# A change to a kernel

A Trainium2 kernel in raw Bass. Each change is traced through the code before it is run; then its result is given, and at the end why.

## The inputs

From the reference program:

~~~python
kernel_name = 'mk_flamingo_gated_d1_seqx_r4_bbd7c3'
~~~

The reference program's inputs, by name, type and shape:

~~~text
x: float32 [8, 256, 256]
ctx_1024: float32 [8, 120, 256]
g_xattn: float32 [1]
g_ffn: float32 [1]
L0_xattn_Wq: float32 [256, 256]
L0_xattn_bq: float32 [256]
L0_xattn_Wk: float32 [256, 256]
L0_xattn_bk: float32 [256]
L0_xattn_Wv: float32 [256, 256]
L0_xattn_bv: float32 [256]
L0_ffn_router_w: float32 [8, 256]
L0_ffn_gate_w: float32 [8, 704, 256]
L0_ffn_up_w: float32 [8, 704, 256]
L0_ffn_down_w: float32 [8, 256, 704]
~~~

## The kernel

This version passes the check below. Parts that the changes do not touch are left out, as marked.

~~~python
from contextlib import ExitStack
import concourse.bass as bass
from concourse import mybir
F32 = mybir.dt.float32
F32R = mybir.dt.float32r
BF16 = mybir.dt.bfloat16
I32 = mybir.dt.int32
U32 = mybir.dt.uint32
ALU = mybir.AluOpType
ACT = mybir.ActivationFunctionType
AX_X = mybir.AxisListType.X
P = 128
B, S, H = 8, 256, 256
K = 120
N = B * S
# ... lines 16 to 21 stand in the diff
HALF = I // 2
GU = C * 2 * I
# ... lines 24 to 30 stand in the diff
BL = (G + P - 1) // P
BLOCK = tuple(min(P, G - P * k) for k in range(BL))
SIZES = (2 * P, 2 * P + 16, G)
FULL = BL - 1
MORE = (N - 1) // G
NP = E + MORE
NT = E * BL
NX = MORE * BL
# ... lines 39 to 44 left out
NORM = H ** -0.5
def flamingo_moe(nc, x, ctxT, g_x, g_f, WqT, WkT, Wv, bv, WrT, Wgu, Wd, WdL, out):
    with ExitStack() as stack:
        def sb(name, shape, dt=F32):
            return stack.enter_context(nc.sbuf_tensor(name, shape, dt))
        def sem(name):
            return stack.enter_context(nc.semaphore(name))
        rows = nc.dram_tensor("x1_rows", (N + 1, H), F32, kind="Internal").ap()
        raw_gu = sb("raw_gu", [P, RAW, GU])
        both = sb("both", [P, C * B * K + CI * H])
        ctx_sb = both[:, 0:C * B * K].rearrange("p (c n) -> p c n", c=C)
        raw_d = both[:, C * B * K - CI * H:].rearrange("p (r c n) -> p r c n", r=2, c=CI)
        wgu = sb("wgu", [P, SPLIT * 2 * C * ROW + LAST], F32R)
        wd = sb("wd", [P, SPLIT, CI, 2, H], F32R)
        xhT = sb("xhT", [P, 2, 2, C, G], F32R)
        wqT = sb("wqT", [P, C, H + 1])
        wrT = sb("wrT", [P, C, E])
# ... lines 62 to 67 stand in the diff
        ones_b = sb("ones_b", [P, P], BF16)
# ... lines 69 to 92 stand in the diff
        slot = sb("slot", [P, NTOK])
        base = sb("base", [P, NTOK])
# ... lines 95 to 102 left out
        expert_x = sb("expert_x", [P, MORE], I32)
# ... lines 104 to 124 stand in the diff
                size *= d
            names = " ".join("abc"[:len(dims)])
            view = room[:, start:start + size]
            if len(dims) > 1:
                view = view.rearrange(f"p ({names}) -> p {names}", **dict(zip("abc", dims)))
            return view, start + size
# ... lines 131 to 139 left out
        def raw_of(j, c):
            return raw_gu[:, j % RAW, 2 * I * c:2 * I * (c + 1)].rearrange("p (o s n) -> p s o n", o=2, s=2)
        def start_of(j, w_part, c):
            return ((j % SPLIT * 2 + w_part) * C + c) * ROW
        def halves(j, w_part, c):
            start = start_of(j, w_part, c)
            both_sides = wgu[:, start:start + 2 * SIDE].rearrange("p (s i) -> p s i", s=2)
            return both_sides[:, :, 0:I].rearrange("p s (o n) -> p s o n", o=2)
        def tails(j, w_part):
            start = start_of(j, w_part, 0)
            return wgu[:, start:start + C * ROW].rearrange("p (c n) -> p c n", c=C)[:, :, I:SIDE]
        def raw_tails(j):
            return raw_gu[:, j % RAW].rearrange("p (c n) -> p c n", c=C)[:, :, 2 * I - LAST:2 * I]
        def weights(j, w_part, c, i, kind):
            first = start_of(j, w_part, c) + (SIDE * kind + P * i if i < CI - 1 else I - LAST)
# ... lines 155 to 173 stand in the diff
        slot_h, _ = part(free_a[:, at:at + NTOK // 2].bitcast(BF16), 0, NTOK)
        at += NTOK // 2
        apart, at = part(free_a, at, THIRD, P)
        tabf, at = part(free_a, at, NT)
        tab2, at = part(free_a, at, NT)
        free_r = raw_gu[:, 0, :]
        iota_x, _ = part(free_r[:, 0:NX * NTOK // 2].bitcast(BF16), 0, NX, NTOK)
        at = NX * NTOK // 2
        past, at = part(free_r, at, NTOK, MORE)
        turns, at = part(free_r, at, NTOK)
        own, at = part(free_r, at, NTOK, E)
        place, at = part(free_r, at, NTOK)
        away, at = part(free_r, at, NTOK)
        far, at = part(free_r, at, NTOK)
        far_h, _ = part(free_r[:, at:at + NTOK // 2].bitcast(BF16), 0, NTOK)
        at += NTOK // 2
        rsel_x, _ = part(free_r[:, at:at + NTOK * 3 * NX].bitcast(BF16), 0, 6, NX, NTOK)
        at += NTOK * 3 * NX
        tabx, at = part(free_r, at, 2, NX)
        iota_k, at = part(free_r, at, MORE, 1)
        done, at = part(free_r, at, MORE, E)
        ends, at = part(free_r, at, 3, E)
        ex_f, at = part(free_r, at, MORE)
# ... lines 197 to 206 left out
        ps = stack.enter_context(nc.psum_tensor("ps", [P, 8, 512], F32))
        d_x = [sem(f"d_x{i}") for i in range(B)]
        d_wv, d_bv, d_wr, d_g = sem("d_wv"), sem("d_bv"), sem("d_wr"), sem("d_g")
        d_ctx = [sem("d_ctx0"), sem("d_ctx1")]
        d_wq = [sem(f"d_wq{c}") for c in range(C)]
        d_gu, d_d = [sem(f"d_gu{j}") for j in range(E + RAW)], [sem(f"d_d{j}") for j in range(E + RAW)]
        a_hg, a_hd = sem("a_hg"), sem("a_hd")
        p_lg, p_ld = sem("p_lg"), sem("p_ld")
        k_pool = sem("k_pool")
        a_tg, t_tg = sem("a_tg"), sem("t_tg")
        t_mt, a_neg, a_mt, a_wqbk = sem("t_mt"), sem("a_neg"), sem("a_mt"), sem("a_wqbk")
        t_v, v_v = sem("t_v"), sem("v_v")
        t_a, a_a = sem("t_a"), sem("a_a")
# ... lines 220 to 239 stand in the diff
        d_more_in, d_more_out = sem("d_more_in"), sem("d_more_out")
# ... lines 241 to 248 left out
        def room_d(j):
            return 1 if j < SPLIT else (j + 1) % 2
# ... lines 251 to 322 left out
        ALL = slice(0, NTOK)
        OWN = 3
# ... lines 325 to 330 stand in the diff
            def ap(t, c):
                return t.rearrange("(c p) n -> p c n", c=c)
            for c in range(C):
# ... lines 334 to 354 stand in the diff
                    sp.dma_start(place[start:start + LAST, CI - 1, :], tail).then_inc(d_d[load_of(j)[0]], 16)
# ... lines 356 to 365 left out
            sp.wait_ge(v_used, 1)
            sizes = [count(sp, j) for j in range(E)]
# ... lines 368 to 374 stand in the diff
                load_d(j, Wd[one].rearrange("o p n -> (o p) n"), WdL[one].rearrange("o p n -> (o p) n"))
            surplus(sp, "sp", run)
            def sent(r):
                def both_of(first):
                    third(sp, "sp", sizes[r + SEATS], lambda: sp.wait_ge(d_scat[r], 16 * (first + BL)),
                          lambda: sp.wait_ge(d_scat[r], 16 * (first + FULL)))
                if r + SEATS < E:
                    third(sp, "sp", sizes[r], lambda: both_of(BL), lambda: both_of(FULL))
                else:
                    third(sp, "sp", sizes[r], lambda: sp.wait_ge(d_scat[r], 16 * BL),
                          lambda: sp.wait_ge(d_scat[r], 16 * FULL))
# ... lines 386 to 388 left out
        def _(pool):
# ... lines 390 to 396 left out
            for make in kinds:
                make().then_inc(k_pool, 1)
            fl = dict(allow_small_or_imprecise_dtypes=True)
            pool.wait_ge(k_pool, 5)
            pool.affine_select(out=ident[:], in_=ident[:], compare_op=ALU.not_equal, fill=1.0, base=0,
                               pattern=[[-1, P]], channel_multiplier=1).then_inc(k_pool, 1)
            pool.affine_select(out=tri[:], in_=tri[:], compare_op=ALU.is_gt, fill=0.0, base=0,
# ... lines 404 to 414 stand in the diff
                    pool.tensor_tensor(lo[where], raw[where], hi[where].bitcast(F32), ALU.subtract)
                if c == C - 1:
                    pool.tensor_tensor(tails(j, 1), raw_tails(j), tails(j, 0).bitcast(F32), ALU.subtract).then_inc(p_lg, 1)
            def low_gu(j, pieces):
# ... lines 419 to 425 stand in the diff
                    ins = pool.tensor_tensor(wd[:, j % SPLIT, some, 1, :], raw[:, some, :],
                                             wd[:, j % SPLIT, some, 0, :].bitcast(F32), ALU.subtract)
                ins.then_inc(p_ld, 1)
            linked = [0]
            def link(ins):
# ... lines 431 to 441 stand in the diff
            link(newton(pool, link, mv2[:, :, 0], rs2[:, 0, :], rs2[:, 1, :], ALL))
            link(pool.tensor_copy(r3[:, 0], rs2[:]))
            link(pool.tensor_tensor(rem[:, 1], rs2[:], r3[:, 0], ALU.subtract))
# ... lines 445 to 454 stand in the diff
            pool.wait_ge(v_tab, 1)
# ... lines 456 to 494 left out
            sizes = []
# ... lines 496 to 501 stand in the diff
            low_d(SPLIT - 1, 1)
# ... lines 503 to 532 left out
        def _(act):
# ... lines 534 to 536 left out
            act.dma_start(xin[:, TB:2 * TB, :], x[1].rearrange("(t p) h -> p t h", p=P)).then_inc(d_x[1], 16)
            cv = ctxT.rearrange("(c p) n -> p c n", c=C)
            for n in range(2):
# ... lines 540 to 546 stand in the diff
                act.activation(MT[:, m, H - 1:H], ps[:, 4 + m, H:H + 1], ACT.Copy)
                act.wait_ge(a_neg, m + 1)
# ... lines 549 to 555 stand in the diff
                    t = TB * i + k
                    ins = act.activation(xn[:, i % 2, k, 0:H - 1], xin[:, t, 0:H - 1], ACT.Identity,
                                         scale=rs1[:, t:t + 1], bias=nm1[:, t:t + 1])
                ins.then_inc(a_xn, 1)
# ... lines 560 to 567 stand in the diff
                    act.wait_ge(t_s, i)
# ... lines 569 to 591 stand in the diff
                c = part * C // parts
                some = slice(None) if parts == C else slice(part % 2, part % 2 + 1)
                high(raw_of(j, c)[:, some], halves(j, 0, c)[:, some])
                if part == parts - 1:
                    high(raw_tails(j), tails(j, 0)).then_inc(a_hg, 1)
            def high_d(j, part, parts):
                size = CI // parts
                some = slice(size * part, size * (part + 1))
# ... lines 600 to 615 stand in the diff
            scored(1)
            turned1(0)
# ... lines 618 to 644 stand in the diff
            for t in range(THIRD):
# ... lines 646 to 652 stand in the diff
                if j and k == FULL:
# ... lines 654 to 663 left out
                act.activation(xh[0:BLOCK[k], k, :], seat(j, k), ACT.Identity,
                               scale=moment(j, k, 0), bias=moment(j, k, 1)).then_inc(a_xh if k < FULL else a_xh3, 1)
# ... lines 666 to 760 left out
        def _(pe):
# ... lines 762 to 771 left out
            def score_weights(q):
                n, m = q // 2, q % 2
                pe.wait_ge(d_ctx[n], 16)
                for c in range(C):
                    if q == 0:
                        pe.wait_ge(a_mt, c + 1)
                    last = pe.matmul(ps[:, A_BANK[q], 0:480], MT[:, c, P * m:P * m + P], ctx_sb[:, c, 480 * n:480 * n + 480],
# ... lines 779 to 794 stand in the diff
                    for c in range(C):
                        last = pe.transpose(ps[:, 0, S * c + P * k:S * c + P * k + P],
                                            xn[:, i % 2, k, P * c:P * c + P], ident[:])
                last.then_inc(t_t1, 1)
# ... lines 799 to 855 stand in the diff
# ... lines 856 to 859 left out
            def spread_gates():
                pe.wait_ge(d_g, 32)
# ... lines 862 to 882 stand in the diff
                    scores(i + 1)
# ... lines 884 to 899 stand in the diff
            for t in range(NTOK):
                last = pe.matmul(ps[:, 0, E * (t + 1):E * (NTOK + 1)].rearrange("p (t e) -> p t e", e=E), ones_b[:],
# ... lines 902 to 913 stand in the diff
# ... lines 914 to 1028 left out
        def _(dve):
            chained = [0]
            def link(ins):
# ... lines 1032 to 1048 stand in the diff
                    for k in range(TB):
                        ins = dve.bn_stats(st1[:, TB * b + k, :], xin[:, TB * b + k, :])
                return ins
# ... lines 1052 to 1055 left out
            def scales(t, chain):
                link(guess(dve, link, mv1[:, t, 1], t))
                newton_fused(dve, chain, mv1[:, t, 0], rs1[:, t], nm1[:, t], t).then_inc(v_st1, 1)
# ... lines 1059 to 1061 left out
            dve.tensor_tensor(wqx[:, :, 0:H - 1], wqT[:, :, 0:H - 1], wqT[:, :, H - 1:H].to_broadcast([P, C, H - 1]),
                              ALU.subtract).then_inc(v_wqx, 1)
            dve.tensor_copy(wqx[:, :, H - 1:H], wqT[:, :, H:H + 1]).then_inc(v_wqx, 1)
            link(measured(0, 2))
            link(moments(FIRST))
# ... lines 1067 to 1107 stand in the diff
                ins.then_inc(v_chain, 1)
                steps[0] += 1
                step = steps[0]
                if step == 5:
                    minima(0)
                else:
                    t = TB * (OWN + 1) + step - 1 - (step > 5)
                    dve.wait_ge(d_x[t // TB], 16)
# ... lines 1116 to 1161 stand in the diff
            link(dve.tensor_reduce(slot[:], rk[:], AX_X, ALU.add))
            link(dve.tensor_tensor(slot_i[:, 0, :], slot[:], base[:], ALU.add))
            dve.tensor_scalar(slot_i[:, 1, :], slot_i[:, 0, :], P - 1, None, ALU.bitwise_and)
            link(dve.tensor_scalar(slot_i[:, 2, :], slot_i[:, 0, :], 7, None, ALU.logical_shift_right))
# ... lines 1166 to 1172 stand in the diff
            dims = [P, NT, NTOK]
            link(dve.tensor_tensor(ohhi[:], iota_hi, slot_h[:].unsqueeze(1).to_broadcast(dims), ALU.is_equal))
            dve.tensor_tensor(uv[:, 0], ohhi[:], iota_t[:].to_broadcast(dims), ALU.mult)
            dve.tensor_scalar(uv[:, 1], ohhi[:], iota_p[:, 0:1], None, ALU.mult).then_inc(v_lo, 1)
# ... lines 1177 to 1246 left out
            for par in range(2):
                dve.wait_ge(d_row[par], 16 * (B // 2))
# ... lines 1249 to 1254 left out
                sizes.append(count(dve, j + 2))
# ... lines 1256 to 1262 stand in the diff
                link(dve.tensor_tensor_scan(ends[:, 0, :], cnt[:, 1, :], ends[:, 1, :], 0.0, ALU.add, ALU.add))
# ... lines 1264 to 1335 left out
~~~

## The check

Each version is built for the chip and then run in the instruction-level simulator with its race detector on. The run must end, and the outputs must be finite and agree with the reference within bounds. A version can fail by a data race, a semaphore race, a deadlock, NaN or inf, wrong values, a read of memory that it has not written, or a refusal by the build. The simulator fills memory that was never written with NaN and refuses most reads of bytes that still belong to an earlier tile.

## Change 1, to the kernel above

~~~diff
--- before.py
+++ after.py
@@ -16,6 +16,10 @@
 E, I = 8, 704
 C = H // P
 TB = S // P
+KB = K + 1
+W = H + E
+SLOTS = 4
+HAND_GU, HAND_D = 1, 2
 NTOK = N // P
 CI = (I + P - 1) // P
 LAST = I - (CI - 1) * P
@@ -24,7 +28,6 @@
 SIDE = I + LAST
 ROW = SIDE + I
 SPLIT = 3
-SHARE = 2
 THIRD = 4
 RAW = 2
 G = 336
@@ -62,6 +65,7 @@
         gates = sb("gates", [P, 2])
         tg = sb("tg", [P, 2])
         tgn = sb("tgn", [P, 1])
+        wrl = sb("wrl", [P, E])
         wrc = sb("wrc", [P, C, E])
         ident = sb("ident", [P, P])
         tri = sb("tri", [P, P], BF16)
@@ -69,24 +73,22 @@
         iota_p = sb("iota_p", [P, 1])
         iota_lo = sb("iota_lo", [P, P], BF16)
         iota_t = sb("iota_t", [P, 1, NTOK], BF16)
-        iota_e = sb("iota_e", [P, 1, E])
+        iota_w = sb("iota_w", [P, 1, E])
         bounds = sb("bounds", [P, 1, MORE])
         MT = sb("MT", [P, C, H])
         negc = sb("negc", [P, C])
         wqbk = sb("wqbk", [P, C])
-        A = sb("A", [P, C, B * K])
-        V = sb("V", [P, B, H])
+        A = sb("A", [P, C, B, K + E])
+        V_all = sb("V_all", [P, B * H])
         xin = sb("xin", [P, NTOK, H])
         mv1 = sb("mv1", [P, NTOK, 2])
         rs1 = sb("rs1", [P, NTOK])
         nm1 = sb("nm1", [P, NTOK])
         nwt = sb("nwt", [P, 4, NTOK])
         negmax = sb("negmax", [P, NTOK])
-        ssum = sb("ssum", [P, NTOK])
         rsum = sb("rsum", [P, NTOK])
         mv2 = sb("mv2", [P, NTOK, 2])
         rs2 = sb("rs2", [P, 2, NTOK])
-        pick = sb("pick", [P, NTOK])
         oh = sb("oh", [P, NTOK + 1, E], BF16)
         cnt = sb("cnt", [P, 4, E])
         over = sb("over", [P, 1])
@@ -104,21 +106,18 @@
         with ExitStack() as early:
             def sb_early(name, shape):
                 return early.enter_context(nc.sbuf_tensor(name, shape, F32))
-            wkT = sb_early("wkT", [P, C, H + 1])
-            wv = sb_early("wv", [P, C, H])
-            bvb = sb_early("bvb", [P, H])
+            wv = sb_early("wv", [P, C, W])
+            bvb = sb_early("bvb", [P, W])
             st1 = sb_early("st1", [P, NTOK, 6])
             xn = sb_early("xn", [P, 2, TB, H])
             xnT = sb_early("xnT", [P, C, S])
-            pT = sb_early("pT", [K, S])
+            pT = sb_early("pT", [KB, S])
             x1 = sb_early("x1", [P, 2, TB, H])
         hT = sb("hT", [P, PARTS, G], F32R)
         st2 = st1
-        bvt = bvb
-        x1T = wkT[:, :, 0:H]
         wqx = xnT
         free_x = xin[:].rearrange("p t h -> p (t h)")
-        free_a = A[:].rearrange("p c n -> p (c n)")
+        free_a = A[:].rearrange("p c b n -> p (c b n)")
         def part(room, start, *dims):
             size = 1
             for d in dims:
@@ -155,19 +154,27 @@
             return wgu[:, first:first + P]
         ohhi, ohlo, uv = sorting(NT)
         ohhi_x, ohlo_x, uv_x = sorting(NX)
-        free_v = V[:].rearrange("p b h -> p (b h)")
-        rsel, _ = part(free_v[:, 0:NTOK * 3 * NT].bitcast(BF16), 0, 6, NT, NTOK)
-        sg, _ = part(free_v, NTOK * 3 * NT, 2, G)
-        mean_w = V[:, B - 1, 0:P]
+        V, at = part(V_all, 0, SLOTS, W)
+        prob, at = part(V_all, at, 2 * TB, KB)
+        sr, at = part(V_all, at, NTOK, E)
+        vr, at = part(V_all, at, NTOK, E)
+        mean_w, at = part(V_all, at, P)
+        rsel, _ = part(V_all[:, 0:NTOK * 3 * NT].bitcast(BF16), 0, 6, NT, NTOK)
+        sg, _ = part(V_all, NTOK * 3 * NT, 2, G)
         free_m = MT[:].rearrange("p c n -> p (c n)")
-        top8, at = part(free_m, 0, NTOK, 8)
-        idx8, _ = part(free_m[:, at:at + NTOK * 8].bitcast(U32), 0, NTOK, 8)
-        iota_hi, _ = part(free_m[:, at + NTOK * 8:at + NTOK * 8 + NT * NTOK // 2].bitcast(BF16), 0, NT, NTOK)
+        lg, at = part(free_m, 0, NTOK, E)
+        top, at = part(free_m, at, NTOK, E)
+        scale, at = part(free_m, at, NTOK)
+        best, at = part(free_m, at, NTOK)
+        first, at = part(free_m, at, NTOK)
+        iota_hi, _ = part(free_m[:, at:at + NT * NTOK // 2].bitcast(BF16), 0, NT, NTOK)
+        early_w = raw_gu[:, 1, :]
+        wkT, at = part(early_w, 0, C, H + 1)
+        wvT, at = part(early_w, at, C, H + P)
         free_q = wqT[:].rearrange("p c n -> p (c n)")
         rk, at = part(free_q, 0, NTOK, E)
         rem, at = part(free_q, at, 2, 2, NTOK)
         beyond, at = part(free_q, at, E, MORE)
-        prob, at = part(free_q, at, TB, K)
         xg, at = part(free_x, 0, SEATS * BL, H)
         xh, at = part(free_a, 0, BL, H)
         slot_f, at = part(free_a, at, NTOK)
@@ -220,20 +227,20 @@
         v_wqx, t_wqbk = sem("v_wqx"), sem("t_wqbk")
         v_chain, v_quiet = sem("v_chain"), sem("v_quiet")
         v_st1, v_guess1, p_st1 = sem("v_st1"), sem("v_guess1"), sem("p_st1")
-        a_xn, v_xn, t_t1, a_xnT = sem("a_xn"), sem("v_xn"), sem("t_t1"), sem("a_xnT")
+        a_xn, t_t1, a_xnT = sem("a_xn"), sem("t_t1"), sem("a_xnT")
         t_s, v_max, a_exp = sem("t_s"), sem("v_max"), sem("a_exp")
         t_t2, a_pT, t_pv = sem("t_t2"), sem("a_pT"), sem("t_pv")
         v_x1, v_aggr = sem("v_x1"), sem("v_aggr")
         d_row = [sem("d_row0"), sem("d_row1")]
         d_zrow = sem("d_zrow")
-        t_t3, a_x1T = sem("t_t3"), sem("a_x1T")
-        t_wr, v_wrc = sem("t_wr"), sem("v_wrc")
+        t_wr, v_wrc, v_ax = sem("t_wr"), sem("v_wrc"), sem("v_ax")
+        t_wvt, a_wvt, t_u, a_u, p_vb = sem("t_wvt"), sem("a_wvt"), sem("t_u"), sem("a_u"), sem("p_vb")
+        v_sr, v_vr = sem("v_sr"), sem("v_vr")
         p_chain = sem("p_chain")
         v_guess, p_r3 = sem("v_guess"), sem("p_r3")
-        v_slot, p_lo, a_lo, a_off = sem("v_slot"), sem("p_lo"), sem("a_lo"), sem("a_off")
+        v_slot, a_lo, a_off = sem("v_slot"), sem("a_lo"), sem("a_off")
         v_rsel, t_stat, v_stat = sem("v_rsel"), sem("t_stat"), sem("v_stat")
         v_sort = sem("v_sort")
-        t_lg, v_oh = sem("t_lg"), sem("v_oh")
         t_rk, v_lo, t_tab, v_tab = sem("t_rk"), sem("v_lo"), sem("t_tab"), sem("v_tab")
         d_gath = [[sem(f"d_gath{r}_{k}") for k in range(FULL)] for r in range(SEATS)]
         d_rest = [sem(f"d_rest{r}") for r in range(SEATS)]
@@ -325,6 +332,8 @@
         FIRST, HERE = slice(0, 2 * TB), slice(2 * TB, TB * (OWN + 1))
         AWAY = slice(TB * (OWN + 1), NTOK)
         A_BANK = (0, 1, 4, 5)
+        def scores_of(i):
+            return ps[:, 2 + 5 * (i % 2), 0:TB * (K + E)].rearrange("p (t k) -> p t k", k=K + E)
         block = stack.enter_context(nc.Block())
         @block.sync
         def _(sp):
@@ -334,21 +343,28 @@
                 sp.dma_start(wkT[:, c, :], WkT[P * c:P * c + P, :]).then_inc(d_wq[c], 16)
             xv = x.rearrange("b (t p) h -> b p t h", p=P)
             sp.dma_start(xin[:, 0:TB, :], xv[0]).then_inc(d_x[0], 16)
-            sp.dma_start(wv[:], ap(Wv, C)).then_inc(d_wv, 16)
+            sp.dma_start(wv[:, :, 0:H], ap(Wv, C)).then_inc(d_wv, 16)
             for b in range(2, B):
                 sp.dma_start(xin[:, TB * b:TB * b + TB, :], xv[b]).then_inc(d_x[b], 16)
-            sp.dma_start(wrT[:], ap(WrT, C)).then_inc(d_wr, 16)
+                if b == 2:
+                    sp.dma_start(wrT[:], ap(WrT, C)).then_inc(d_wr, 16)
+                    sp.dma_start(wrl[:], WrT[H - 1:H, :].to_broadcast([P, E])).then_inc(d_wr, 16)
             def load_gu(j, of):
                 if j >= RAW:
-                    sp.wait_ge(a_hg, j - RAW + 1)
+                    if j - RAW >= HAND_GU:
+                        sp.wait_ge(a_hg, j - RAW + 1 - HAND_GU)
                     sp.wait_ge(p_lg, j - RAW + 1)
+                elif j == 1:
+                    sp.wait_ge(t_u, 2)
                 sp.dma_start(raw_gu[:, j % RAW], of).then_inc(d_gu[load_of(j)[0]], 16)
             def load_d(j, of, tail):
                 if j == SPLIT:
                     sp.wait_ge(a_xhT, 1)
                 elif j:
-                    sp.wait_ge(a_hd, j if j < SPLIT else j - 1)
-                    sp.wait_ge(p_ld, j if j < SPLIT else j - 1)
+                    before = j if j < SPLIT else j - 1
+                    if before > HAND_D:
+                        sp.wait_ge(a_hd, before - HAND_D)
+                    sp.wait_ge(p_ld, before)
                 place = raw_d[:, room_d(j)]
                 sp.dma_start(place[:, 0:CI - 1].rearrange("p c n -> p (c n)"), of).then_inc(d_d[load_of(j)[0]], 16)
                 for start in (0, LAST):
@@ -368,7 +384,7 @@
             def run(j):
                 if j == E:
                     sp.wait_ge(v_where, 2)
-                sp.wait_ge(a_hg, j - RAW + 1)
+                sp.wait_ge(a_hg, j - RAW + 1 - HAND_GU)
                 e = sp.value_load(expert_x[0:1, j - E:j - E + 1], min_val=0, max_val=E - 1)
                 one = bass.ds(e, 1)
                 load_gu(j, Wgu[one].rearrange("o p n -> (o p) n"))
@@ -404,11 +420,12 @@
                                pattern=[[1, P]], channel_multiplier=-1).then_inc(k_pool, 1)
             pool.iota(iota_p[:], pattern=[[0, 1]], base=0, channel_multiplier=1, **fl).then_inc(k_pool, 1)
             pool.iota(iota_lo[:], pattern=[[1, P]], base=0, channel_multiplier=0, **fl).then_inc(k_pool, 1)
-            pool.iota(iota_e[:].rearrange("p a b -> p (a b)"), pattern=[[1, E]], base=0, channel_multiplier=0, **fl).then_inc(k_pool, 1)
+            pool.iota(iota_w[:].rearrange("p a b -> p (a b)"), pattern=[[-1, E]], base=E, channel_multiplier=0, **fl).then_inc(k_pool, 1)
             pool.iota(iota_t[:].rearrange("p a b -> p (a b)"), pattern=[[1, NTOK]], base=-NTOK, channel_multiplier=0, **fl).then_inc(k_pool, 1)
             pool.iota(bounds[:].rearrange("p a b -> p (a b)"), pattern=[[G, MORE]], base=G, channel_multiplier=0, **fl).then_inc(k_pool, 1)
             def low_gu_chunk(j, c, pieces):
-                pool.wait_ge(a_hg, j + 1)
+                if j >= HAND_GU:
+                    pool.wait_ge(a_hg, j + 1 - HAND_GU)
                 raw, hi, lo = raw_of(j, c), halves(j, 0, c), halves(j, 1, c)
                 for n in range(pieces):
                     where = (slice(None), n // 2, n % 2) if pieces > 1 else slice(None)
@@ -419,7 +436,8 @@
                 for c in range(C):
                     low_gu_chunk(j, c, pieces)
             def low_d(j, pieces):
-                pool.wait_ge(a_hd, j + 1)
+                if j >= HAND_D:
+                    pool.wait_ge(a_hd, j + 1 - HAND_D)
                 raw = raw_d[:, room_d(j)]
                 for c in range(0, CI, CI // pieces):
                     some = slice(c, c + CI // pieces)
@@ -431,11 +449,26 @@
                 linked[0] += 1
                 ins.then_inc(p_chain, 1)
                 pool.wait_ge(p_chain, linked[0])
+            pool.wait_ge(d_bv, 16)
+            pool.wait_ge(a_tg, 2)
+            pool.wait_ge(a_u, 2)
+            pool.tensor_scalar(V[96:P], bvb[96:P].unsqueeze(1).to_broadcast([P - 96, SLOTS, W]), tgn[96:P, 0:1], None,
+                               ALU.mult).then_inc(p_vb, 1)
             pool.wait_ge(v_guess1, 1)
             newton(pool, link, mv1[:, AWAY, 0], rs1[:, AWAY], nm1[:, AWAY], AWAY).then_inc(p_st1, 1)
-            for e in range(SPLIT - 1):
+            def own_d(e):
+                pool.wait_ge(d_d[e], 48)
+                link(pool.tensor_copy(wd[:, e % SPLIT, :, 0, :], raw_d[:, room_d(e)]))
                 low_d(e, 3)
+            def own_gu(e):
+                pool.wait_ge(d_gu[e], 16)
+                for c in range(C):
+                    pool.tensor_copy(halves(e, 0, c), raw_of(e, c))
+                link(pool.tensor_copy(tails(e, 0), raw_tails(e)))
                 low_gu(e, 4)
+            own_d(0)
+            own_gu(0)
+            own_d(1)
             pool.wait_ge(t_a, 4)
             pool.iota(iota_hi.rearrange("p (e k) t -> p e k t", e=E), pattern=[[NTOK, E], [1, BL], [0, NTOK]], base=0, channel_multiplier=0, **fl).then_inc(k_pool, 1)
             pool.wait_ge(v_guess, 1)
@@ -445,10 +478,6 @@
             link(pool.tensor_copy(r3[:, 1], rem[:, 1]))
             link(pool.tensor_tensor(rem[:, 0], rem[:, 1], r3[:, 1], ALU.subtract))
             pool.tensor_copy(r3[:, 2], rem[:, 0]).then_inc(p_r3, 1)
-            pool.wait_ge(v_slot, 1)
-            for t in range(NTOK - SHARE, NTOK):
-                ins = pool.tensor_scalar(ohlo[:, t, :], iota_lo[:], slot_f[:, t:t + 1], None, ALU.is_equal)
-            ins.then_inc(p_lo, 1)
             for par in range(2):
                 pool.wait_ge(d_row[par], 16 * (B // 2))
             pool.wait_ge(d_zrow, 16)
@@ -496,6 +525,7 @@
             for j in range(AHEAD):
                 gather_full(j)
                 gather_rest(j)
+            low_gu(1, 1)
             low_gu_chunk(SPLIT - 1, 0, 1)
             low_gu_chunk(SPLIT - 1, 1, 1)
             gather_full(AHEAD)
@@ -540,7 +570,7 @@
                 act.dma_start(ctx_sb[:, :, 480 * n:480 * n + 480], cv[:, :, 480 * n:480 * n + 480]).then_inc(d_ctx[n], 16)
             act.dma_start(gates[0:1, 0:1], g_x).then_inc(d_g, 16)
             act.dma_start(gates[0:1, 1:2], g_f).then_inc(d_g, 16)
-            act.dma_start(bvb[:], bv.to_broadcast([P, H])).then_inc(d_bv, 16)
+            act.dma_start(bvb[:, 0:H], bv.to_broadcast([P, H])).then_inc(d_bv, 16)
             for m in range(C):
                 act.wait_ge(t_mt, m + 1)
                 act.activation(negc[:, m:m + 1], ps[:, 4 + m, H - 1:H], ACT.Copy, scale=-1.0).then_inc(a_neg, 1)
@@ -549,7 +579,10 @@
                 act.activation(MT[:, m, 0:H - 1], ps[:, 4 + m, 0:H - 1], ACT.Identity,
                                bias=negc[:, m:m + 1]).then_inc(a_mt, 1)
             def norm1(i):
-                act.wait_ge(v_st1, 1 if i < 2 else 2)
+                if i <= OWN:
+                    act.wait_ge(v_st1, 1 if i < 2 else 2)
+                else:
+                    act.wait_ge(p_st1, 1)
                 if i >= 2:
                     act.wait_ge(t_t1, i - 1)
                 for k in range(TB):
@@ -560,8 +593,8 @@
             def scored(q):
                 n, m = q // 2, q % 2
                 act.wait_ge(t_a, q + 1)
-                act.activation(A[:, m, 480 * n:480 * n + 480], ps[:, A_BANK[q], 0:480], ACT.Identity, scale=-1.0,
-                               bias=wqbk[:, m:m + 1]).then_inc(a_a, 1)
+                act.activation(A[:, m, 4 * n:4 * n + 4, 0:K], ps[:, A_BANK[q], 0:480].rearrange("p (b k) -> p b k", k=K), ACT.Identity,
+                               scale=-1.0, bias=wqbk[:, m:m + 1]).then_inc(a_a, 1)
             def turned1(i):
                 act.wait_ge(t_t1, i + 1)
                 if i:
@@ -569,23 +602,25 @@
                 act.activation(xnT[:].rearrange("p c s -> p (c s)"), ps[:, 0, :], ACT.Copy).then_inc(a_xnT, 1)
             def exps(i):
                 act.wait_ge(v_max, i + 1)
-                if i:
-                    act.wait_ge(t_t2, i)
+                if i >= 2:
+                    act.wait_ge(t_t2, i - 1)
+                    act.wait_ge(v_x1, i - 1)
                 for k in range(TB):
-                    t = TB * i + k
-                    ins = act.activation(prob[:, k, :], ps[:, 2 + 5 * (i % 2), K * k:K * k + K], ACT.Exp, scale=-1.0,
-                                         bias=negmax[:, t:t + 1], accum_out=ssum[:, t:t + 1])
+                    t, at = TB * i + k, TB * (i % 2) + k
+                    ins = act.activation(prob[:, at, 0:K], scores_of(i)[:, k, 0:K], ACT.Exp, scale=-1.0,
+                                         bias=negmax[:, t:t + 1], accum_out=prob[:, at, K:KB])
                 ins.then_inc(a_exp, 1)
             def turned2(i):
                 act.wait_ge(t_t2, i + 1)
                 if i:
                     act.wait_ge(t_pv, i)
-                act.activation(pT[:], ps[0:K, 3, 0:S], ACT.Copy).then_inc(a_pT, 1)
-            def turned3(i):
-                act.wait_ge(t_t3, i + 1)
-                if i:
-                    act.wait_ge(t_lg, i)
-                act.activation(x1T, ps[:, 1, :].rearrange("p (c s) -> p c s", c=C), ACT.Copy).then_inc(a_x1T, 1)
+                act.activation(pT[:], ps[0:KB, 3, 0:S], ACT.Copy).then_inc(a_pT, 1)
+            def turned_wv(c):
+                act.wait_ge(t_wvt, c + 1)
+                act.activation(wvT[:, c, 0:H], ps[:, 2 + c, 0:H], ACT.Copy).then_inc(a_wvt, 1)
+            def turned_bv():
+                act.wait_ge(t_wvt, C + 1)
+                act.activation(wvT[:, :, H:H + P], ps[:, 3, 0:C * P].rearrange("p (c n) -> p c n", c=C), ACT.Copy).then_inc(a_wvt, 1)
             def high(src, dst):
                 return act.activation(dst, src, ACT.Copy)
             def high_gu(j, part, parts):
@@ -600,16 +635,14 @@
                 last = high(raw_d[:, room_d(j), some, :], wd[:, j % SPLIT, some, 0, :])
                 if part == parts - 1:
                     last.then_inc(a_hd, 1)
-            def split_first(step):
-                e, kind = step // 3, step % 3
-                if kind == 0:
-                    act.wait_ge(d_d[e], 48)
-                    high_d(e, 0, 1)
-                else:
-                    act.wait_ge(d_gu[e], 16)
-                    high_gu(e, kind - 1, 2)
+            def split_first_gu(e):
+                act.wait_ge(d_gu[e], 16)
+                for part in range(2):
+                    high_gu(e, part, 2)
             act.wait_ge(t_wqbk, 1)
             act.activation(wqbk[:], ps[:, 6, 0:C], ACT.Copy, scale=-1.0).then_inc(a_wqbk, 1)
+            for c in range(C):
+                turned_wv(c)
             norm1(0)
             act.wait_ge(a_wqbk, 1)
             scored(0)
@@ -618,27 +651,33 @@
             norm1(1)
             act.wait_ge(t_tg, 1)
             act.activation(tg[:], ps[:, 7, 0:2], ACT.Tanh, scale=float(H)).then_inc(a_tg, 1)
+            act.wait_ge(a_tg, 1)
+            act.activation(tgn[:], tg[:, 0:1], ACT.Copy, scale=NORM).then_inc(a_tg, 1)
+            turned_bv()
             exps(0)
             turned1(1)
+            act.wait_ge(t_u, 1)
+            act.activation(wv[:, :, H:W], ps[:, 7, 16:16 + C * E].rearrange("p (c e) -> p c e", c=C), ACT.Copy).then_inc(a_u, 1)
             scored(2)
             norm1(2)
+            act.wait_ge(t_u, 2)
+            act.activation(bvb[:, H:W], ps[:, 7, 32:32 + E], ACT.Copy).then_inc(a_u, 1)
             scored(3)
             for i in range(B):
                 turned2(i)
-                if i + 2 < B:
-                    turned1(i + 2)
                 if i:
                     act.wait_ge(v_x1, i)
                     act.dma_start(rv[i - 1], x1[:, (i - 1) % 2]).then_inc(d_row[(i - 1) % 2], 16)
-                    turned3(i - 1)
+                if i + 3 < B:
+                    norm1(i + 3)
                 if i + 1 < B:
                     exps(i + 1)
-                    split_first(i)
+                if i + 2 < B:
+                    turned1(i + 2)
+            split_first_gu(1)
             act.wait_ge(v_x1, B)
             act.dma_start(rv[B - 1], x1[:, (B - 1) % 2]).then_inc(d_row[(B - 1) % 2], 16)
             act.dma_start(rows[N:N + 1, :], x1[0:1, (B - 1) % 2, 0, :]).then_inc(d_zrow, 16)
-            turned3(B - 1)
-            split_first(B - 1)
             act.wait_ge(v_slot, 1)
             for t in range(THIRD):
                 act.activation(apart[:, t, :], iota_lo[:], ACT.Abs, scale=-1.0, bias=slot_f[:, t:t + 1]).then_inc(a_off, 1)
@@ -646,7 +685,9 @@
                 act.wait_ge(a_off, t + 1)
                 ins = act.activation(ohlo[:, t, :], apart[:, t, :], ACT.Relu, scale=-1.0, bias=1.0)
             ins.then_inc(a_lo, 1)
-            split_first(B)
+            act.wait_ge(d_d[SPLIT - 1], 48)
+            high_d(SPLIT - 1, 0, 1)
+            split_first_gu(SPLIT - 1)
             def gathered(j, k):
                 if j and k == 0:
                     act.wait_ge(t_tx, j)
@@ -779,16 +820,37 @@
                                      start=(c == 0), stop=(c == C - 1))
                 last.then_inc(t_a, 1)
             def router_mean():
-                pe.wait_ge(d_wr, 16)
-                pe.wait_ge(a_a, 4)
+                pe.wait_ge(d_wr, 32)
+                pe.wait_ge(k_pool, 5)
                 for c in range(C):
-                    last = pe.matmul(ps[:, 5, 0:E], mean_w, wrT[:, c, :], start=(c == 0), stop=(c == C - 1))
+                    last = pe.matmul(ps[:, 6, 8:8 + E], mean_w, wrT[:, c, :], start=(c == 0), stop=(c == C - 1))
                 last.then_inc(t_wr, 1)
+            def turn_wv():
+                pe.wait_ge(d_wv, 16)
+                pe.wait_ge(k_pool, 6)
+                for c in range(C):
+                    for m in range(C):
+                        last = pe.transpose(ps[:, 2 + c, P * m:P * m + P], wv[:, m, P * c:P * c + P], ident[:])
+                    last.then_inc(t_wvt, 1)
+            def turn_bv():
+                pe.wait_ge(d_bv, 16)
+                pe.wait_ge(a_wvt, C)
+                for c in range(C):
+                    last = pe.transpose(ps[:, 3, P * c:P * c + P], bvb[:, P * c:P * c + P], ident[:])
+                last.then_inc(t_wvt, 1)
+            def router_values(m):
+                if m == 0:
+                    pe.wait_ge(v_wrc, 1)
+                    pe.wait_ge(a_wvt, C)
+                elif m == C:
+                    pe.wait_ge(a_wvt, C + 1)
+                for c in range(C):
+                    last = pe.matmul(ps[:, 7, 16 + E * m:16 + E * m + E], wvT[:, c, P * m:P * m + P], wrc[:, c, :],
+                                     start=(c == 0), stop=(c == C - 1))
+                if m:
+                    last.then_inc(t_u, 1)
             def turn1(i):
-                if i < OWN:
-                    pe.wait_ge(a_xn, i + 1)
-                else:
-                    pe.wait_ge(v_xn, i + 1 - OWN)
+                pe.wait_ge(a_xn, i + 1)
                 if i:
                     pe.wait_ge(a_xnT, i)
                 for k in range(TB):
@@ -799,57 +861,49 @@
             def context(i):
                 if i:
                     pe.wait_ge(v_v, i)
+                else:
+                    pe.wait_ge(a_u, 1)
+                    pe.wait_ge(v_wrc, 1)
                 for c in range(C):
-                    last = pe.matmul(ps[0:K, 6, 0:H], ctx_sb[:, c, K * i:K * i + K], wv[:, c, :],
+                    last = pe.matmul(ps[0:K, 6, 0:W], ctx_sb[:, c, K * i:K * i + K], wv[:, c, :],
                                      start=(c == 0), stop=(c == C - 1))
                 last.then_inc(t_v, 1)
             def scores(i):
                 pe.wait_ge(a_xnT, i + 1)
-                if i >= 2:
+                if i == 0:
+                    pe.wait_ge(a_wvt, 1)
+                    pe.wait_ge(v_ax, 1)
+                elif i == 1:
+                    pe.wait_ge(a_tg, 1)
+                    pe.wait_ge(a_u, 2)
+                else:
                     pe.wait_ge(a_exp, i - 1)
-                bank = 2 + 5 * (i % 2)
+                    pe.wait_ge(v_sr, i - 1)
                 for k in range(TB):
                     for c in range(C):
-                        last = pe.matmul(ps[:, bank, K * k:K * k + K], xnT[:, c, P * k:P * k + P],
-                                         A[:, c, K * i:K * i + K], start=(c == 0), stop=(c == C - 1))
+                        last = pe.matmul(scores_of(i)[:, k, :], xnT[:, c, P * k:P * k + P],
+                                         A[:, c, i, :], start=(c == 0), stop=(c == C - 1))
                 last.then_inc(t_s, 1)
             def turn2(i):
                 pe.wait_ge(a_exp, i + 1)
                 if i:
                     pe.wait_ge(a_pT, i)
+                else:
+                    pe.wait_ge(a_wvt, C + 1)
                 for k in range(TB):
-                    last = pe.transpose(ps[0:K, 3, P * k:P * k + P], prob[:, k, :], ident[:])
+                    last = pe.transpose(ps[0:KB, 3, P * k:P * k + P], prob[:, TB * (i % 2) + k, :], ident[:])
                 last.then_inc(t_t2, 1)
             def values(i):
                 pe.wait_ge(a_pT, i + 1)
                 pe.wait_ge(v_v, i + 1)
                 if i:
-                    pe.wait_ge(v_x1, i)
-                else:
-                    pe.wait_ge(a_a, 3)
+                    pe.wait_ge(v_vr, i)
+                else:
+                    pe.wait_ge(a_a, 4)
                 for k in range(TB):
-                    last = pe.matmul(ps[:, 4, H * k:H * k + H], pT[:, P * k:P * k + P], V[0:K, i, :],
+                    last = pe.matmul(ps[:, 4 + k, 0:W], pT[:, P * k:P * k + P], V[0:KB, i % SLOTS, :],
                                      start=True, stop=True)
                 last.then_inc(t_pv, 1)
-            def turn3(i):
-                pe.wait_ge(v_x1, i + 1)
-                if i:
-                    pe.wait_ge(a_x1T, i)
-                for k in range(TB):
-                    for c in range(C):
-                        last = pe.transpose(ps[:, 1, S * c + P * k:S * c + P * k + P],
-                                            x1[:, i % 2, k, P * c:P * c + P], ident[:])
-                last.then_inc(t_t3, 1)
-            def logits(i):
-                pe.wait_ge(a_x1T, i + 1)
-                pe.wait_ge(v_wrc, 1)
-                if i:
-                    pe.wait_ge(v_oh, i)
-                for k in range(TB):
-                    for c in range(C):
-                        last = pe.matmul(ps[:, 5, E * k:E * k + E], x1T[:, c, P * k:P * k + P], wrc[:, c, :],
-                                         start=(c == 0), stop=(c == C - 1))
-                last.then_inc(t_lg, 1)
             def query_bias():
                 pe.wait_ge(v_wqx, 2)
                 for m in range(C):
@@ -862,21 +916,26 @@
                 pe.wait_ge(k_pool, 5)
                 pe.matmul(ps[:, 7, 0:2], mean_w[0:1, :], gates[0:1, :], start=True, stop=True).then_inc(t_tg, 1)
             query_bias()
-            for _ in range(7):
+            for _ in range(5):
                 pe.matmul(ps[:, 7, 0:2 * H], quiet[:, 0:P], quiet[:], start=True, stop=True)
+            turn_wv()
             score_weights(0)
             score_weights(1)
+            router_mean()
             pe.wait_ge(k_pool, 12)
             pe.wait_ge(a_a, 1)
             turn1(0)
-            pe.wait_ge(d_wv, 16)
-            context(0)
             spread_gates()
             pe.wait_ge(a_a, 2)
             scores(0)
+            turn_bv()
             turn1(1)
+            for m in range(C):
+                router_values(m)
             score_weights(2)
+            router_values(C)
             score_weights(3)
+            context(0)
             for i in range(B):
                 turn2(i)
                 if i + 1 < B:
@@ -884,16 +943,12 @@
                 if i + 2 < B:
                     turn1(i + 2)
                 values(i)
-                if i:
-                    turn3(i - 1)
                 if i + 1 < B:
                     context(i + 1)
-                if i:
-                    logits(i - 1)
-                else:
-                    router_mean()
-            turn3(B - 1)
-            logits(B - 1)
+            def spin(n):
+                for _ in range(n):
+                    pe.matmul(ps[:, 1, 0:P], ones_b[:], tri[:], start=True, stop=True)
+            spin(28)
             pe.wait_ge(v_sort, 1)
             pe.matmul(ps[:, 0, 0:(NTOK + 1) * E], tri[:], oh[:].rearrange("p t e -> p (t e)"), start=True, stop=False,
                       skip_group_check=True)
@@ -902,12 +957,8 @@
                                  oh[:, t:t + 1, :].to_broadcast([P, NTOK - t, E]), start=False, stop=(t == NTOK - 1),
                                  skip_group_check=True)
             last.then_inc(t_rk, 1)
-            def spin(n):
-                for _ in range(n):
-                    pe.matmul(ps[:, 1, 0:P], ones_b[:], tri[:], start=True, stop=True)
             spin(52)
             pe.wait_ge(v_lo, 1)
-            pe.wait_ge(p_lo, 1)
             pe.wait_ge(a_lo, 1)
             for t in range(NTOK):
                 last = pe.matmul(ps[:, 2, 0:2 * NT], ohlo[:, t, :], uv[:, :, :, t].rearrange("p a n -> p (a n)"),
@@ -1032,17 +1083,6 @@
                 chained[0] += 1
                 ins.then_inc(v_chain, 1)
                 dve.wait_ge(v_chain, chained[0])
-            def norm1(i):
-                if i > OWN:
-                    dve.wait_ge(p_st1, 1)
-                else:
-                    dve.wait_ge(v_st1, 2)
-                dve.wait_ge(t_t1, i - 1)
-                for k in range(TB):
-                    t = TB * i + k
-                    ins = dve.tensor_scalar(xn[:, i % 2, k, 0:H - 1], xin[:, t, 0:H - 1], rs1[:, t:t + 1], nm1[:, t:t + 1],
-                                            ALU.mult, ALU.add)
-                ins.then_inc(v_xn, 1)
             def measured(lo, hi):
                 for b in range(lo, hi):
                     dve.wait_ge(d_x[b], 16)
@@ -1067,41 +1107,39 @@
             scales(FIRST, link)
             def context(i):
                 dve.wait_ge(t_v, i + 1)
-                dve.scalar_tensor_tensor(out=V[0:K, i, :], in0=ps[0:K, 6, 0:H], scalar=tgn[0:K, 0:1], in1=bvt[0:K, :],
-                                         op0=ALU.mult, op1=ALU.add).then_inc(v_v, 1)
+                dve.tensor_scalar(V[0:K, i % SLOTS, :], ps[0:K, 6, 0:W], tgn[0:K, 0:1], None, ALU.mult).then_inc(v_v, 1)
             def minima(i):
                 dve.wait_ge(t_s, i + 1)
-                dve.tensor_reduce(negmax[:, TB * i:TB * i + TB], ps[:, 2 + 5 * (i % 2), 0:TB * K].rearrange("p (t k) -> p t k", k=K),
-                                  AX_X, ALU.min).then_inc(v_max, 1)
+                dve.tensor_reduce(negmax[:, TB * i:TB * i + TB], scores_of(i)[:, :, 0:K], AX_X, ALU.min).then_inc(v_max, 1)
+                dve.tensor_copy(sr[:, TB * i:TB * i + TB, :], scores_of(i)[:, :, K:K + E]).then_inc(v_sr, 1)
+            def sums(i):
+                dve.wait_ge(a_exp, i + 1)
+                at = TB * (i % 2)
+                link(dve.reciprocal(rsum[:, TB * i:TB * i + TB].unsqueeze(2), prob[:, at:at + TB, K:KB]))
             def residual(i):
-                dve.wait_ge(a_exp, i + 1)
-                link(dve.reciprocal(rsum[:, TB * i:TB * i + TB], ssum[:, TB * i:TB * i + TB]))
                 dve.wait_ge(t_pv, i + 1)
                 if i >= 2:
                     dve.wait_ge(d_row[i % 2], 16 * (i // 2))
-                    dve.wait_ge(t_t3, i - 1)
                 for k in range(TB):
                     t = TB * i + k
-                    ins = dve.scalar_tensor_tensor(out=x1[:, i % 2, k, :], in0=ps[:, 4, H * k:H * k + H],
+                    ins = dve.scalar_tensor_tensor(out=x1[:, i % 2, k, :], in0=ps[:, 4 + k, 0:H],
                                                    scalar=rsum[:, t:t + 1], in1=xin[:, t, :],
                                                    op0=ALU.mult, op1=ALU.add)
                 ins.then_inc(v_x1, 1)
-            def statistics(i):
-                dve.wait_ge(v_x1, i + 1)
-                for k in range(TB):
-                    ins = dve.bn_stats(st2[:, TB * i + k, :], x1[:, i % 2, k, :])
-                link(ins)
+            def statistics(i, k):
+                dve.bn_stats(st2[:, TB * i + k, :], x1[:, i % 2, k, :]).then_inc(v_chain, 1)
+                chained[0] += 1
+            def moments2(i):
+                dve.wait_ge(v_chain, chained[0])
                 for k in range(TB):
                     ins = dve.bn_aggr(mv2[:, TB * i + k, :], st2[:, TB * i + k, :])
                 ins.then_inc(v_aggr, 1)
-            def route(i):
-                dve.wait_ge(t_lg, i + 1)
-                for k in range(TB):
-                    ins = dve.max(top8[:, TB * i + k, :], ps[:, 5, E * k:E * k + E])
-                link(ins)
-                for k in range(TB):
-                    ins = dve.max_index(idx8[:, TB * i + k, :], top8[:, TB * i + k, :], ps[:, 5, E * k:E * k + E])
-                ins.then_inc(v_oh, 1)
+            def router_part(i):
+                dve.tensor_copy(vr[:, TB * i:TB * i + TB, :], ps[:, 4:4 + TB, H:W]).then_inc(v_vr, 1)
+            def logits(t, values):
+                dims = [P, t.stop - t.start, E]
+                link(dve.tensor_tensor(lg[:, t], values, scale[:, t].unsqueeze(2).to_broadcast(dims), ALU.mult))
+                link(dve.tensor_tensor(lg[:, t], lg[:, t], sr[:, t], ALU.add))
             steps = [0]
             def link_across(ins):
                 chained[0] += 1
@@ -1116,46 +1154,60 @@
                     dve.bn_stats(st1[:, t, :], xin[:, t, :])
                 dve.wait_ge(v_chain, chained[0])
             dve.memset(oh[:, NTOK, :], 0.0)
-            link(measured(2, OWN + 1))
+            measured(2, 3)
+            dve.wait_ge(d_wr, 32)
+            dims = [P, C, B, E]
+            dve.tensor_tensor(A[:, :, :, K:K + E], wrT[:].unsqueeze(2).to_broadcast(dims),
+                              wrl[:].unsqueeze(1).unsqueeze(1).to_broadcast(dims), ALU.subtract).then_inc(v_ax, 1)
+            link(measured(3, OWN + 1))
             link(moments(HERE))
+            dve.wait_ge(t_wr, 1)
+            for c in range(C):
+                ins = dve.tensor_tensor(wrc[:, c, :], wrT[:, c, :], ps[:, 6, 8:8 + E], ALU.subtract)
+            ins.then_inc(v_wrc, 1)
             scales(HERE, link_across)
             dve.wait_ge(v_st1, 2)
             link(moments(AWAY))
             guess(dve, link, mv1[:, AWAY, 1], AWAY).then_inc(v_guess1, 1)
-            dve.wait_ge(a_tg, 1)
-            link(dve.tensor_scalar(tgn[:], tg[:, 0:1], NORM, None, ALU.mult))
-            dve.wait_ge(d_bv, 16)
-            link(dve.tensor_scalar(bvt[:], bvb[:], tgn[:, 0:1], None, ALU.mult))
+            dve.wait_ge(a_tg, 2)
+            dve.wait_ge(p_vb, 1)
             context(0)
-            def router_columns():
-                dve.wait_ge(t_wr, 1)
-                for c in range(C):
-                    ins = dve.tensor_tensor(wrc[:, c, :], wrT[:, c, :], ps[:, 5, 0:E], ALU.subtract)
-                ins.then_inc(v_wrc, 1)
             dve.wait_ge(k_pool, 12)
-            for i in range(B + 1):
-                if i:
-                    residual(i - 1)
-                if i == 1:
-                    router_columns()
-                if i >= 2:
-                    route(i - 2)
-                if i + 1 < B:
-                    minima(i + 1)
-                if i + 3 < B:
-                    norm1(i + 3)
-                if i:
-                    statistics(i - 1)
-                if i + 1 < B:
-                    context(i + 1)
+            minima(1)
+            for i in range(B - 1):
+                sums(i)
+                residual(i)
+                router_part(i)
+                context(i + 1)
+                dve.wait_ge(v_x1, i + 1)
+                statistics(i, 0)
+                if i + 2 < B:
+                    minima(i + 2)
+                statistics(i, 1)
+                moments2(i)
+            sums(B - 1)
+            link(dve.tensor_tensor(scale[:], rsum[:], rs1[:], ALU.mult))
+            dve.wait_ge(v_sr, B)
+            dve.wait_ge(v_vr, B - 1)
+            EARLY, LATE = slice(0, NTOK - TB), slice(NTOK - TB, NTOK)
+            logits(EARLY, vr[:, EARLY])
+            dve.wait_ge(t_pv, B)
+            logits(LATE, ps[:, 4:4 + TB, H:W])
+            dims = [P, NTOK, E]
+            link(dve.tensor_reduce(best[:], lg[:], AX_X, ALU.max))
+            link(dve.tensor_tensor(top[:], lg[:], best[:].unsqueeze(2).to_broadcast(dims), ALU.is_equal))
+            link(dve.tensor_tensor(top[:], top[:], iota_w[:].to_broadcast(dims), ALU.mult))
+            link(dve.tensor_reduce(first[:], top[:], AX_X, ALU.max))
+            dve.tensor_tensor(oh[:, 0:NTOK, :], iota_w[:].to_broadcast(dims), first[:].unsqueeze(2).to_broadcast(dims),
+                              ALU.is_equal).then_inc(v_sort, 1)
+            dve.tensor_scalar(base[:], first[:], -float(N), float(E * N), ALU.mult, ALU.add)
+            residual(B - 1)
+            dve.wait_ge(v_x1, B)
+            for k in range(TB):
+                statistics(B - 1, k)
+            moments2(B - 1)
             dve.wait_ge(v_aggr, B)
             guess(dve, link, mv2[:, :, 1], ALL).then_inc(v_guess, 1)
-            route(B - 1)
-            dve.wait_ge(v_oh, B)
-            link(dve.tensor_copy(pick[:], idx8[:, :, 0]))
-            dve.tensor_tensor(oh[:, 0:NTOK, :], iota_e[:].to_broadcast([P, NTOK, E]), pick[:].unsqueeze(2).to_broadcast([P, NTOK, E]),
-                              ALU.is_equal).then_inc(v_sort, 1)
-            dve.tensor_scalar(base[:], pick[:], float(N), None, ALU.mult)
             dve.wait_ge(v_sort, 1)
             dve.wait_ge(t_rk, 1)
             link(dve.tensor_tensor(rk[:], ps[:, 0, 0:NTOK * E].rearrange("p (t e) -> p t e", e=E), oh[:, 0:NTOK, :], ALU.mult))
@@ -1166,7 +1218,7 @@
             dve.tensor_copy(slot_f[:], slot_i[:, 1, :]).then_inc(v_slot, 1)
             dve.tensor_copy(slot_h[:], slot_i[:, 2, :]).then_inc(v_slot, 1)
             dve.wait_ge(v_slot, 1)
-            for t in range(THIRD, NTOK - SHARE):
+            for t in range(THIRD, NTOK):
                 dve.tensor_scalar(ohlo[:, t, :], iota_lo[:], slot_f[:, t:t + 1], None, ALU.is_equal)
             dve.wait_ge(v_slot, 2)
             dve.wait_ge(k_pool, 13)
@@ -1256,7 +1308,7 @@
             def where():
                 dve.wait_ge(p_more, 1)
                 dve.wait_ge(p_ld, E)
-                dve.wait_ge(a_hd, E)
+                dve.wait_ge(a_hd, E - HAND_D)
                 link(dve.tensor_tensor(past[:], slot[:].unsqueeze(2).to_broadcast([P, NTOK, MORE]), bounds[:].to_broadcast([P, NTOK, MORE]), ALU.is_ge))
                 link(dve.tensor_reduce(turns[:], past[:], AX_X, ALU.add))
                 link(dve.memset(ends[:, 1, :], 0.0))
~~~

### Trace

1. Hunks in order.
 - Constants: KB=121, W=264, SLOTS=4, HAND_GU=1, HAND_D=2; SHARE goes.
 - Buffers: `wrl` and `iota_w` are new. A becomes [P,2,8,128] and V becomes V_all[P,2048]. ssum and pick go. wkT leaves the early stack; wv and bvb widen to 264, and pT gets 121 rows.
 - Views: V, prob, sr, vr and mean_w sit in V_all. lg, top, scale, best, first and iota_hi sit in MT. wkT and wvT sit in raw_gu slot 1.
 - Semaphores: v_xn, t_t3, a_x1T, p_lo, t_lg and v_oh go. v_ax, t_wvt, a_wvt, t_u, a_u, p_vb, v_sr and v_vr arrive.
 - SP: wrT is loaded earlier, wrl is added, load_gu(1) waits t_u, and thresholds shift by HAND.
 - Pool: bias rows of V, own_d/own_gu, low_gu(1) later, no ohlo share.
 - ACT: all norm1, turned_wv/bv, exps into prob, reordered loop, tgn.
 - PE: turn_wv, turn_bv, router_values, router_mean in bank 6, scores 128 wide, values in banks 4 and 5; turn3 and logits go.
 - DVE: sr and vr copies, logits by sums, index by iota_w, all ohlo from THIRD; `where` waits a_hd E-2.

2. Do the views fit? V_all: 4*264=1056, prob 4*121 → 1540, sr → 1668, vr → 1796, mean_w → 1924, within 2048. rsel takes 16*3*24=1152 and sg 672 more, to 1824. MT: 128+128+48=304, plus 192 for iota_hi gives 496 of 512. Slot 1: 514+768=1282 of 2816. All fit, and the early stack shrinks.

3. Can raw weights overwrite wkT or wvT too soon? `elif j == 1: sp.wait_ge(t_u, 2)`. t_u rises for m=1 and m=2, and the last read of wvT is `router_values(C)`. The Trainium skill's TensorE page says matmuls complete in program order, so the earlier wkT reads, those of query_bias included, are done as well.

4. Do the hand-over counts agree? Pool makes the high parts of D 0, D 1 and GU 0. ACT's first a_hg is expert 1, and the wait is 1+1-1=1. ACT's first a_hd is expert 2, and the wait is 3-2=1. load_d(1) has before=1 and waits p_ld 1; load_d(2) waits p_ld 2; load_d(3) waits a_xhT. load_gu(2) waits p_lg 1 only, and Pool was its only reader. load_gu(3) waits a_hg 1 and p_lg 2. p_lg order stays 0,1,2 because `low_gu(1, 1)` precedes the chunks of expert 2. The PE's expert waits are left out.

5. Does Pool read its high part after writing it? `link(pool.tensor_copy(wd...))` waits p_chain before low_d. own_gu links its last copy, behind the others in the queue. The same partitions belong to the same core.

6. Does startup deadlock? PE: turn_wv, score_weights(0), (1), router_mean, a_a 1, turn1(0), gates, a_a 2, scores(0). scores(0) needs a_xnT 1, a_wvt 1, v_ax 1. ACT has already run turned_wv, norm1(0), scored(0), scored(1), turned1(0). turn_bv then feeds turned_bv, router_values feeds a_u 1, and router_values(C) feeds a_u 2. Pool's p_vb needs a_u 2, and DVE's context(0) follows. No cycle forms.

7. Loop, i=0: ACT turned2(0), norm1(3) (t_t1 2), exps(1) (v_max 2), turned1(2). PE turn2(0), scores(1), turn1(2) (a_xn 3, already made), values(0), context(1). i=1: turn1(3) needs a_xn 4 and a_xnT 3, both made at ACT i=0. exps(2) needs v_max 3; DVE gives it in its iteration 0 after scores(2), which needs v_sr 1 and a_exp 1. Last: norm1(7) at i=4, values(7) needs v_vr 7, given by DVE i=6. All of these can be met.

8. Is prob reused safely? exps(2) waits t_t2 1 and v_x1 1; sums(0) sits before residual(0) on DVE. V slot: context(4) writes slot 0 after t_pv 4. Rows 120 to 127 are written only by Pool, whose p_vb DVE waits on, and start partition 96 holds 32 partitions.

9. Are the values right? V row 120 is tgn*bv and prob column 120 is the sum, so dividing restores the bias. Columns H:W hold Wv·wrc. sr is xn·(wr − wr_last), equal to xn·wr because normalised x sums to zero; row 255 of A's extra columns is zero. lg = values*rsum*rs1 + sr is rs1 times the centred logit, and a positive factor keeps the argmax. iota_w is 8..1, so the maximum keeps the first index, and base = -N*first + 8N.

10. Does `scale` read Pool's rs1 in order? DVE no longer waits p_st1, but ACT's norm1(4) does, and sums(B-1) waits a_exp 8 behind it. This order holds.

11. Are PSUM bytes ordered? context(0) overwrites bank 6 after v_wrc and a_u 1; scores(1) overwrites bank 7 after a_tg 1 and a_u 2; turn2(0) overwrites bank 3 after a_wvt 3; values(0) takes banks 4 and 5 after a_a 4; values(i) waits v_vr i, which follows residual(i-1) on DVE. Every byte overlap has a wait.

12. Are banks ordered as well as bytes? router_mean writes bank 6 columns 8:16 with no wait on a_wqbk, whose ACT read is columns 0:2; long PE work lies between. router_values(0) writes bank 7 column 16 on, unordered with ACT's tg read of 0:2. router_values(C) writes 32:40, unordered with ACT's read of 16:32. The sr copy follows the v_max increment, so exps(i) may read the same bank with it. The skill's PSUM page counts all of these as hardware collisions on the chip. Bytes are disjoint in every case, or both sides read. Whether the simulator's detector works by bank is not shown; this is the main danger.

13. Do the late overlays hold? lg over MT follows t_a 4 through values(0)'s a_a 4. st2 reuses st1 after moments(AWAY). ohlo from THIRD to 15 is DVE's, 0 to 3 ACT's, so all 16 are written and p_lo is not needed.

14. Weighing: data flow, counts and arithmetic close. The riskiest new access is wvT/wkT in raw_gu slot 1, closed by `sp.wait_ge(t_u, 2)`. The one open fault is unordered use of one PSUM bank at disjoint columns. The forecast is a pass, with a bank conflict as the alternative.

Verdict before the run: it passes the check (chance of passing: 60 in 100).

### Result

The version failed with a data race.

~~~text
PsumBankConflict: PSUM bank conflict (core 0): PE WRITE(ps) and the earlier Activation READ(ps) both use PSUM bank 6, partitions 0-31, and nothing orders them: the earlier instruction is Activation instruction #15 and engine PE is only synchronized with Activation instructions through #14.
Prior Instruction I-1337 : ACT Activation wait:S[t_wqbk]>=1 out=[dt.float32@wqbk_set:[[2, 128], [1, 2]]] in=[dt.float32@ps_set+3072:[[4096, 128], [1, 2]], 0, -1, 0] func=ActivationFunctionType.Copy  update:S[a_wqbk]++1
Current Instruction I-2679 :  PE Matmult wait:S[k_pool]>=5 out=[dt.float32@ps_set+3080:[[4096, 128], [1, 8]]] in=[dt.float32@wrT_set:[[16, 128], [1, 8]], dt.float32@V_all_set+1796:[[2048, 128], [1, 128]]] start_tensor_calc=True stop_tensor_calc=False tile_size=(128, 128) tile_position=(0, 0) 
~~~

## Trying a fix

Step 12 names this fault: `router_mean` (PE I-2679, offset 3080) and the `wqbk` copy (ACT I-1337, offset 3072, instruction #15) share bank 6, PE synchronized only through #14. Its other pairs need order too: both `router_values` writes in bank 7, and the `sr` copy beside `exps`.

~~~diff
--- before.py
+++ after.py
@@ -822,4 +822,5 @@
             def router_mean():
                 pe.wait_ge(d_wr, 32)
+                pe.wait_ge(a_wqbk, 1)
                 pe.wait_ge(k_pool, 5)
                 for c in range(C):
@@ -841,7 +842,9 @@
             def router_values(m):
                 if m == 0:
+                    pe.wait_ge(a_tg, 1)
                     pe.wait_ge(v_wrc, 1)
                     pe.wait_ge(a_wvt, C)
                 elif m == C:
+                    pe.wait_ge(a_u, 1)
                     pe.wait_ge(a_wvt, C + 1)
                 for c in range(C):
@@ -1111,6 +1114,6 @@
             def minima(i):
                 dve.wait_ge(t_s, i + 1)
+                dve.tensor_copy(sr[:, TB * i:TB * i + TB, :], scores_of(i)[:, :, K:K + E]).then_inc(v_sr, 1)
                 dve.tensor_reduce(negmax[:, TB * i:TB * i + TB], scores_of(i)[:, :, 0:K], AX_X, ALU.min).then_inc(v_max, 1)
-                dve.tensor_copy(sr[:, TB * i:TB * i + TB, :], scores_of(i)[:, :, K:K + E]).then_inc(v_sr, 1)
             def sums(i):
                 dve.wait_ge(a_exp, i + 1)
~~~

Each PE write now follows the ACT read of its bank, and `v_max` rises behind both DVE reads, so `exps` starts after them. The new waits close no cycle: `a_wqbk` needs only `query_bias`, `a_tg` follows `norm1(1)`, and `a_u` 1 needs `t_u` 1, `turn_bv`, `turn1(1)` and `minima(0)`, all fed earlier. The remaining risk is a second fault in the left-out expert code or in the overlays, which the early stop hid. Chance of passing: 77 in 100.

The patched version failed with a data race.

~~~text
RaceCondition: Serialization hazard (Pool instruction with Q7 core 0 reading SBUF partitions 96-111 then Pool instruction with Q7 core 6 reading SBUF partitions 96-111): the earlier instruction is Pool instruction #18 and engine Pool is only synchronized with Pool instructions through #17 when the current instruction issues; two Q7 cores both reading, or both writing, the same 16 SBUF partitions at the same time can corrupt data and hang the Pool engine (seen on trn2 hardware). Make the Pool engine wait for the earlier instruction's completion before it issues the current one.
Earlier instruction:
[cut]
~~~

### A second try, on top of the first

The bank conflict at `router_mean` is gone, and another fault that the early stop hid now shows. The message names Pool instruction #18, whose Q7 core 0 reads partitions 96-111, then an instruction whose core 6 reads them, with Pool synchronized only through #17. The first fits `pool.tensor_scalar(V[96:P], ...)`, added by change 1: cores count from start partition 96, so core 0 serves 96-111. Next comes `newton`, likely on all partitions like its operands, where core 6 serves them. `wait_ge(v_guess1, 1)` follows DVE alone, and nothing waits for `p_vb` on Pool. The later text is cut. One repair is to make Pool wait for that completion, as the message puts it; directly behind it, one wait covers every later instruction. No other printed Pool instruction starts above partition 0.

~~~diff
--- before.py
+++ after.py
@@ -455,4 +455,5 @@
             pool.tensor_scalar(V[96:P], bvb[96:P].unsqueeze(1).to_broadcast([P - 96, SLOTS, W]), tgn[96:P, 0:1], None,
                                ALU.mult).then_inc(p_vb, 1)
+            pool.wait_ge(p_vb, 1)
             pool.wait_ge(v_guess1, 1)
             newton(pool, link, mv1[:, AWAY, 0], rs1[:, AWAY], nm1[:, AWAY], AWAY).then_inc(p_st1, 1)
~~~

`p_vb` rises once, when the bias rows are complete, so Pool reaches `newton` with that instruction finished, and reads and writes by cores 0 and 1 no longer overlap those of cores 6 and 7. The wait depends only on the instruction before it, so no cycle and no count changes. Instructions through #17 are already ordered. What stays open is a later fault in the loop, the overlays or the left-out expert code. Chance of passing: 80 in 100.

The patched version passed the check.

The pass confirms that the five patched places together leave nothing the check reports; it tests no hunk alone, and the patched version was not run on a chip. The patch cures both faults and keeps the change; it gives up Pool's overlap of the `V[96:P]` instruction with `newton`, whose body is left out, so its partitions were inferred. The instructions in the second message are cut as well, so the pair was inferred from the core and partition numbers; the pass fits it. "`a_wqbk` needs only `query_bias`" is false: ACT first waits on `t_mt` and `a_neg` in its queue.

## Why change 1 failed

Two rules decide the case. The first comes from the first message: PSUM accesses of two engines are ordered by bank and partitions, not by bytes, so disjoint columns do not help. The Trainium skill's PSUM page has the same unit, bank × 32-partition quadrant: accesses that overlap in time raise `PSUM_COLLISION`, and the read can return wrong data even at disjoint columns. In the kernel before the change `router_mean` used bank 5 after `a_a` 4, and the first later write of bank 6, `context(0)`, stood behind `a_a` 1, while `scored(0)` follows the `wqbk` read on ACT.

The second rule comes from the second message: two Q7 cores both reading, or both writing, the same 16 partitions need a completion wait or an explicit drain between their instructions, because queue order on Pool does not join the cores. Before the change DVE added the bias in `scalar_tensor_tensor`, and no printed Pool instruction started above partition 0. A chip would be harmed only when the accesses overlap in time; how often was not run.

The trace in hindsight. Step 12 found the exact pair and then discounted it with "long PE work lies between" and "Whether the simulator's detector works by bank is not shown". Elapsed work is not an order. Step 11 closed on "Every byte overlap has a wait", though bytes are the wrong unit for PSUM, and step 14 ranked a found fault below a pass. Listing each bank 6 access with its completion wait would have shown that only ACT waited on `a_wqbk`.

Step 14 also called this "The one open fault". Step 8 noted "start partition 96 holds 32 partitions" and checked only that the range was legal. Step 5 relied on "The same partitions belong to the same core", which is true of the copies and subtractions it looked at, all from partition 0, but holds only while the operands start at the same partition. Asking which core serves them would have shown the second fault.

The patched version also orders the other pairs of step 12. No run reported those by themselves, so their failure is likely, not shown. The sizes in step 2 recount correctly.

To carry over. When a small PSUM result is moved into spare columns of a bank that another engine reads or writes, look for a completion wait between every such cross-engine pair by bank and 32-partition quadrant, reads against reads included. Disjoint columns and long work in between close nothing. When a Pool instruction starts above partition 0, count its Q7 cores from that start and look for a completion wait or an explicit drain between it and every earlier or later Pool instruction in which another core also reads, or also writes, the same 16 partitions, not only the adjacent one.
